# A change to a kernel

A Trainium2 kernel in raw Bass. Each change is traced through the code before it is run; then its result is given, and at the end why.

## The inputs

The reference program's inputs, by name, type and shape:

~~~text
x: float32 [6250, 128]
src: int32 [100000]
dst: int32 [100000]
L0_gnn_W: float32 [128, 128]
L0_gnn_att_src: float32 [8, 16]
L0_gnn_att_dst: float32 [8, 16]
L0_gnn_bias: float32 [128]
L0_gnn_bn_gamma: float32 [128]
L0_gnn_bn_beta: float32 [128]
L1_gnn_W: float32 [128, 128]
L1_gnn_b: float32 [128]
L1_gnn_gamma: float32 [128]
L1_gnn_beta: float32 [128]
L2_gnn_W_pre: float32 [256, 128]
L2_gnn_b_pre: float32 [128]
L2_gnn_W_post: float32 [1664, 128]
L2_gnn_b_post: float32 [128]
L2_gnn_W_lin: float32 [128, 128]
L2_gnn_b_lin: float32 [128]
L2_gnn_gamma: float32 [128]
L2_gnn_beta: float32 [128]
L3_gnn_W_l: float32 [128, 128]
L3_gnn_b_l: float32 [128]
L3_gnn_W_r: float32 [128, 128]
L3_gnn_b_r: float32 [128]
L3_gnn_att: float32 [128]
L3_gnn_bias: float32 [128]
~~~

## The kernel

This version passes the check below. Parts that the changes do not touch are left out, as marked.

~~~python
import concourse.bass as bass
from concourse import mybir
from contextlib import ExitStack
import math
F32, I32, BF16 = mybir.dt.float32, mybir.dt.int32, mybir.dt.bfloat16
ALU, ACT, AX = mybir.AluOpType, mybir.ActivationFunctionType, mybir.AxisListType
P = 128
D = 128
N = 6250
E = 100000
TILES = -(-N // P)
LAST = N - (TILES - 1) * P
# ... lines 13 to 15 left out
GROUP = 8
GROUPS = -(-(CHUNKS + TILES - 1) // GROUP)
STEPS = GROUPS * GROUP
IT = -(-(STEPS + GROUP) // P)
SPAD = IT * P
SLOTS = GROUP * P
BIG = 1e38
HEADS, HF = 8, 16
LN_EPS = BN_EPS = STD_EPS = 1e-5
# ... lines 25 to 29 left out
PICKS = -(-CHUNKS // GROUP)
PICKED = PICKS * GROUP
RING = 16
SETTLED = 12
COUNTED = GROUP
# ... lines 35 to 45 left out
    sb("eye", [P, P], F32)
    sb("iota_row", [P, P], F32)
    sb("iota_col", [P, 1], F32)
    sb("ones", [P, P], F32)
    sb("mhalf", [P, P], F32)
    sb("loc", [P, SPAD], F32)
    sb("src_idx", [P, SPAD], I32)
    sb("chunk_src", [P, PICKED], I32)
    sb("rows", [65, SPAD], I32)
# ... lines 55 to 58 left out
    sb("X", [P, TILES, D], F32)
# ... lines 60 to 73 left out
    for name, shape, dt in (
        ("step_rows", (CHUNKS + 2, 2 * P), I32),
        ("keys", (P + SPAD * P + P,), F32),
        ("row_loc", (SPAD * P,), BF16),
        ("row_start", (SPAD * P,), BF16),
        ("row_end", (SPAD * P,), BF16),
# ... lines 80 to 90 left out
def wait(eng, sem, value):
    if isinstance(value, int) and value <= 0:
        return
    eng.wait_ge(sem, value)
# ... lines 95 to 119 left out
def load_tiles(nc, engine, row, lo, n, top=TILES - 1):
    _, vals = nc.values_load_multi_w_load_instructions(
        row[0:1, bass.ds(lo, n)], engines=[engine], min_val=0, max_val=top,
        skip_runtime_bounds_check_because="the row is clamped to the last tile when it is built")
    return vals
def load_slots(nc, engine, g, lo):
    _, vals = nc.values_load_multi_w_load_instructions(
        g["slot_row"][:, bass.ds(lo, GROUP)], engines=[engine], min_val=0, max_val=RING * GROUP - 1,
        skip_runtime_bounds_check_because="the row holds the low bits of the chunks' numbers")
    return vals
def load_picks(nc, engine, g, k):
    _, vals = nc.values_load_multi_w_load_instructions(
        g["pick_row"][:, 4 * k:4 * k + 4], engines=[engine], min_val=16 * GROUP, max_val=16 * GROUP * GROUPS)
# ... lines 133 to 148 left out
def build_steps(nc, g, x, src, dst, w, H0, XPA, lo_f, hi_f):
    with ExitStack() as ctx:
        def sb(name, shape, dt):
            return ctx.enter_context(nc.sbuf_tensor(name, shape, dt))
        sem = Semaphores(nc, g, "")
        CN = 3
        NCN = -(-TILES // CN)
        XCN = 4
        NC0 = D + 2 * HEADS
        RT = 2 * CN
        NRT = -(-TILES // RT)
# ... lines 160 to 168 left out
        before = sb("before", [P, IT, SPAD], BF16)
        ones_bf = sb("ones_bf", [P, P], BF16)
        tile_f = sb("tile_f", [1, SPAD], F32)
        chunk_f = sb("chunk_f", [P, IT], F32)
# ... lines 173 to 175 left out
        ef = sb("ef", [P, IT, 2 * P], F32)
        locp = sb("locp", [P, IT, P], F32)
        v = sb("v", [P, IT, P], F32)
        v2 = sb("v2", [P, IT, P], F32)
        key = sb("key", [P, IT, P], F32)
# ... lines 181 to 183 left out
        b_loc = sb("b_loc", [P, IT, P], BF16)
        b_start = sb("b_start", [P, IT, P], BF16)
        b_end = sb("b_end", [P, IT, P], BF16)
        b_first = sb("b_first", [P, IT, P], BF16)
        carried = sb("carried", [P, IT], F32)
        carried_own = sb("carried_own", [P, IT], F32)
        by_chunk = sb("by_chunk", [P, IT, P], I32)
        by_chunk_f = sb("by_chunk_f", [P, IT, P], F32)
        slots = sb("slots", [33, SPAD], I32)
        ready = sb("ready", [65, 4, GROUPS], I32)
        raw = sb("raw", [SRC_ROWS, SRC_COLS], I32)
        part = ints[0:SRC_ROWS, 0:SRC_COLS]
        row_stats = sb("row_stats", [P, TILES, 6], F32)
        row_mv = sb("row_mv", [P, TILES, 2], F32)
        rstd = sb("rstd", [P, TILES], F32)
        nmr = sb("nmr", [P, TILES], F32)
        HT = sb("HT", [P, 2, CN * P], F32)
        ps_c = ctx.enter_context(nc.psum_tensor("ps_c", [P, 2, 512], F32))
# ... lines 202 to 207 stand in the diff
        first_of = sb("first_of", [P, HEADS], F32)
        own_head = sb("own_head", [P, HEADS], F32)
        AB = sb("AB", [P, 2 * HEADS], F32)
        first_loads = [
            (g["W0"][:, 0:D], w["L0_gnn_W"]),
            (att01[:, 0:1], w["L0_gnn_att_src"].rearrange("h (f o) -> (h f) o", o=1)),
            (att01[:, 1:2], w["L0_gnn_att_dst"].rearrange("h (f o) -> (h f) o", o=1)),
# ... lines 215 to 225 left out
        ] + [(g["norms"][:, i:i + 1], w[name].unsqueeze(1)) for i, name in enumerate((
            "L0_gnn_bn_gamma", "L0_gnn_bn_beta", "L1_gnn_gamma", "L1_gnn_beta", "L2_gnn_gamma", "L2_gnn_beta"))]
        consts = sem("consts")
# ... lines 229 to 233 left out
        ab_done = sem("ab_done")
        setup = sem("setup")
# ... lines 236 to 238 left out
        v_done = sem("v_done")
        first_step = sem("first_step")
        counted = sem("counted")
# ... lines 242 to 244 left out
        rows_out = sem("rows_out")
        turned = sem("turned")
        raw_in = sem("raw_in")
        by_chunk_in = sem("by_chunk_in")
        readied = sem("readied")
        split = sem("split")
        x_in = [sem(f"x_in{c}") for c in range(5)]
        first_in = sem("first_in")
        n_stats = sem("n_stats")
        n_var = sem("n_var")
        n_scaled = sem("n_scaled")
        n_root = sem("n_root")
        n_shift = sem("n_shift")
        n_rows = sem("n_rows")
        n_turned = sem("n_turned")
        n_ht = sem("n_ht")
# ... lines 261 to 266 stand in the diff
            return min((j + 1) * CN, TILES) - j * CN
        def root_tiles(i):
            return slice(i * RT, min((i + 1) * RT, TILES))
        with nc.Block() as block:
            @block.gpsimd
            def _(pool):
                pool.memset(g["eye"][:], 0.0).then_inc(setup, 1)
                pool.memset(g["ones"][:], 1.0).then_inc(setup, 1)
                pool.memset(ones_bf[:], 1.0).then_inc(setup, 1)
                pool.memset(g["mhalf"][:], -0.5).then_inc(setup, 1)
                pool.memset(tail[:, 0:P], 0).then_inc(setup, 1)
                pool.memset(tail[:, P:2 * P], -1).then_inc(setup, 1)
                pool.memset(last_dst[:], 0).then_inc(setup, 1)
                pool.memset(padrow[:], -1.0).then_inc(setup, 1)
                pool.memset(g["X"][:, TILES - 1, :], 0.0).then_inc(setup, 1)
                pool.memset(by_chunk[:, IT - 1, :], 0).then_inc(setup, 1)
                pool.iota(ints[:], pattern=[[1, SPAD]], base=0, channel_multiplier=0).then_inc(setup, 1)
                pool.iota(intp[:], pattern=[[P, IT]], base=0, channel_multiplier=1).then_inc(setup, 1)
# ... lines 285 to 302 stand in the diff
                sp.dma_start(raw[:], src.rearrange("(p c) -> p c", p=SRC_ROWS)).then_inc(raw_in, 16)
                sp.dma_start(g["step_rows"][0:FULL, 0:P],
                             src[0:FULL * P].rearrange("(c e) -> c e", e=P)).then_inc(copied, 16)
                sp.dma_start(g["step_rows"][0:FULL, P:2 * P],
                             dst[0:FULL * P].rearrange("(c e) -> c e", e=P)).then_inc(copied, 16)
                sp.wait_ge(setup, 12)
                sp.dma_start(tail[0:1, 0:TAIL], src[FULL * P:E].unsqueeze(0)).then_inc(tail_in, 16)
# ... lines 310 to 312 left out
                sp.dma_start(last_dst[:, 0:whole],
                             lasts[0:whole * P, :].rearrange("(k p) o -> p (k o)", p=P),
                             allow_slow_non_contiguous=True).then_inc(last_in, 16)
                sp.dma_start(last_dst[0:FULL - whole * P, whole:whole + 1],
                             lasts[whole * P:FULL, :], allow_slow_non_contiguous=True).then_inc(last_in, 16)
                sp.dma_start(last_dst[FULL - whole * P:CHUNKS - whole * P, whole:whole + 1],
# ... lines 319 to 330 stand in the diff
                sp.dma_start(by_chunk[FULL - whole * P:CHUNKS - whole * P, whole, 0:TAIL], src[FULL * P:E].unsqueeze(0)).then_inc(by_chunk_in, 16)
                body = g["keys"][P:P + SPAD * P].rearrange("(k p e) -> p k e", p=P, e=P)
                sp.wait_ge(v_done, 14)
                sp.dma_start(body, key[:]).then_inc(keys_out, 16)
                sp.dma_start(g["keys"][0:P].unsqueeze(0), padrow[:]).then_inc(keys_out, 16)
                sp.dma_start(g["keys"][P + SPAD * P:2 * P + SPAD * P].unsqueeze(0), padrow[:]).then_inc(keys_out, 16)
                sp.wait_ge(keys_out, 48)
# ... lines 338 to 357 stand in the diff
                    act.wait_ge(n_shift, j // 2 + 1)
                    for t in range(own_tiles(j).start, own_tiles(j).stop):
                        ins = nc.scalar.activation(H0[:, t, :], g["X"][:, t, :], ACT.Relu, bias=nmr[:, t:t + 1], scale=rstd[:, t:t + 1])
                    ins.then_inc(n_rows, 1)
                def columns_of(j):
# ... lines 363 to 369 stand in the diff
                act.wait_ge(w_turned, 1)
                nc.scalar.copy(WT[:], ps_t[:, 0, 0:P]).then_inc(wt_in, 1)
                act.wait_ge(w_product, 1)
                nc.scalar.copy(g["W0"][:, D:NC0], ps_t[:, 2, 0:2 * HEADS]).then_inc(w_done, 1)
                for j in range(NCN + 2):
                    if j < NCN:
                        rows_of(j)
                    if 0 <= j - 1 < NCN:
# ... lines 378 to 383 left out
            def _(dve):
                V = nc.vector
                n = [0]
                def step(ins):
                    n[0] += 1
                    ins.then_inc(v_done, 1)
                def then(ins):
                    step(ins)
                    dve.wait_ge(v_done, n[0])
                dve.wait_ge(setup, 12)
                def tell_apart():
                    dve.wait_ge(raw_in, 16)
                    V.tensor_single_scalar(part, raw[:], P - 1, op=ALU.bitwise_and).then_inc(split, 1)
# ... lines 397 to 399 left out
                    V.tensor_single_scalar(part, raw[:], 7, op=ALU.logical_shift_right).then_inc(split, 1)
                    dve.wait_ge(split, 3)
                    V.tensor_copy(hi_f[:], part).then_inc(split, 1)
                def row_statistics(i):
                    dve.wait_ge(x_in[root_tiles(i).start // (XCN * CN)], 16)
                    for t in range(root_tiles(i).start, root_tiles(i).stop):
                        ins = V.bn_stats(row_stats[:, t, :], g["X"][:, t, :])
                    ins.then_inc(n_stats, 1)
                    dve.wait_ge(n_stats, i + 1)
                    for t in range(root_tiles(i).start, root_tiles(i).stop):
                        ins = V.bn_aggr(row_mv[:, t, :], row_stats[:, t, :])
                    ins.then_inc(n_var, 1)
                def row_shift(i):
                    dve.wait_ge(n_root, i + 1)
                    V.scalar_tensor_tensor(nmr[:, root_tiles(i)], row_mv[:, root_tiles(i), 0], -1.0, rstd[:, root_tiles(i)],
                                           ALU.mult, ALU.mult).then_inc(n_shift, 1)
                V.tensor_copy(g["iota_row"][:], ints[:, 0:P]).then_inc(consts, 1)
                V.tensor_copy(iota_s[:], ints[:]).then_inc(consts, 1)
# ... lines 418 to 424 stand in the diff
                then(V.tensor_scalar(big[:], iota_p[:], float(CHUNKS), 1e6, ALU.is_ge, ALU.mult))
                then(V.tensor_tensor(fin[:], fin[:], big[:], ALU.max))
# ... lines 427 to 435 stand in the diff
                    cols = slice(h * HALF, (h + 1) * HALF)
                    ins = V.tensor_tensor(tile_f[:, cols], iota_s[0:1, cols], ps_c[0:1, h, 0:HALF], ALU.subtract)
                then(ins)
                for h in range(2):
                    ins = V.tensor_copy(slots[32:33, h * HALF:(h + 1) * HALF], ps_c[32:33, h, 0:HALF])
                then(ins)
                V.tensor_scalar(g["tile_row"][:], tile_f[:], float(TILES - 1), None, ALU.min).then_inc(consts, 1)
                last_chunks = ps_c[64:65, :, 0:HALF].rearrange("o h (k s) -> o h k s", s=GROUP)[:, :, :, GROUP - 1]
                for r in range(4):
                    for h, width in enumerate((HALF // GROUP, GROUPS - HALF // GROUP)):
# ... lines 446 to 483 stand in the diff
                V.scalar_tensor_tensor(carried_own[:], key[:, :, 0], 0.0, carried[:], ALU.is_gt, ALU.mult).then_inc(first_step, 1)
# ... lines 485 to 538 stand in the diff
                    wait(pe, n_xpa, j - 1)
                    for u in range(own_width(j)):
                        ins = nc.tensor.matmul((ps_p, ps_o)[j % 2][:, u * NC0:(u + 1) * NC0], HT[:, j % 2, u * P:(u + 1) * P],
# ... lines 542 to 568 stand in the diff
class ResidualNorm:
    def __init__(self, nc, g, ctx, name, norm, ch, products, rows_ring, residual=True):
        self.nc, self.g, self.ch, self.residual = nc, g, ch, residual
        self.n = -(-TILES // ch)
        self.R = rows_ring
        def sb(n, shape, dt=F32):
            return ctx.enter_context(nc.sbuf_tensor(name + n, shape, dt))
        self.sem = sem = Semaphores(nc, g, name)
# ... lines 577 to 585 left out
        self.rstd = sb("rstd", [P, TILES])
        self.nmr = sb("nmr", [P, TILES])
        self.H = sb("H", [P, rows_ring, ch, D])
        self.TB = ctx.enter_context(nc.psum_tensor(name + "TB", [P, 2, 512], F32))
        self.TP = None
        if products:
            self.HT = sb("HT", [P, 2, ch, P])
            self.TP = ctx.enter_context(nc.psum_tensor(name + "TP", [P, 2, 512], F32))
# ... lines 594 to 603 left out
        self.x_in = sem("x_in")
# ... lines 605 to 607 left out
        self.root = sem("root")
# ... lines 609 to 617 left out
    def tiles(self, j):
        return slice(j * self.ch, min((j + 1) * self.ch, TILES))
    def width(self, j):
        return min((j + 1) * self.ch, TILES) - j * self.ch
    def cols(self, j):
        return slice(j * self.ch * P, min((j + 1) * self.ch, TILES) * P)
    def columns_in(self, act, j, bias):
        act.wait_ge(self.ut_turned, j + 1)
        self.nc.scalar.activation(self.UT[:, self.cols(j)], self.TB[:, j % 2, 0:self.width(j) * P], ACT.Identity,
                                  bias=bias).then_inc(self.ut_in, 1)
    def column_stats(self, dve, j):
        lo = j * self.ch * P
        dve.wait_ge(self.ut_in, j + 1)
        self.nc.vector.bn_stats(self.cs[:, j, :], self.UT[:, lo:min(N, lo + self.ch * P)]).then_inc(self.col_stats, 1)
    def column_scale(self, dve):
        V = self.nc.vector
# ... lines 634 to 641 left out
    def column_root(self, pool):
# ... lines 643 to 645 left out
        pool.tensor_tensor(self.ccol[:], self.ccol[:], self.g["mhalf"][:, 0:1], ALU.pow).then_inc(self.col_root, 1)
    def apply(self, act, j):
        act.wait_ge(self.col_ready, 1)
        cols = self.UT[:, self.cols(j)]
        self.nc.scalar.activation(cols, cols, ACT.Relu, bias=self.shf[:], scale=self.scl[:]).then_inc(self.applied, 1)
    def back(self, pe, j, rows=None):
        pe.wait_ge(self.applied, j + 1)
        wait(pe, self.x_in, j - 1)
        for u in range(self.width(j)):
            t = j * self.ch + u
            out, column = self.TB[:, j % 2, u * P:(u + 1) * P], self.UT[:, t * P:(t + 1) * P]
            if rows is None:
                ins = self.nc.tensor.transpose(out, column, self.g["eye"][:])
            else:
                self.nc.tensor.matmul(out, column, self.g["eye"][:], start=True, stop=False)
                ins = self.nc.tensor.matmul(out, self.g["eye"][:], rows[:, t, :], start=False, stop=True)
        ins.then_inc(self.tb_done, 1)
    def add(self, dve, j):
        X = self.g["X"][:, self.tiles(j), :].rearrange("p t d -> p (t d)")
        dve.wait_ge(self.tb_done, j + 1)
        self.nc.vector.tensor_tensor(X, self.TB[:, j % 2, 0:self.width(j) * P], X, ALU.add).then_inc(self.x_in, 1)
    def statistics(self, dve, j):
        V = self.nc.vector
        t0 = j * self.ch
        dve.wait_ge(self.x_in, j + 1)
# ... lines 671 to 677 left out
    def row_root(self, pool, j):
        rstd = self.rstd[:, self.tiles(j)]
        pool.wait_ge(self.row_var, j + 1)
        pool.tensor_scalar(rstd, self.mv[:, self.tiles(j), 1], 1.0, LN_EPS, ALU.mult, ALU.add).then_inc(self.scaled, 1)
        pool.wait_ge(self.scaled, j + 1)
        pool.tensor_tensor(rstd, rstd, self.g["mhalf"][:, 0:self.width(j)], ALU.pow).then_inc(self.root, 1)
    def shift(self, dve, j):
        dve.wait_ge(self.root, j + 1)
# ... lines 686 to 705 left out
            ins = pool.tensor_scalar(self.H[:, j % self.R, u, :], self.g["X"][:, t, :], self.rstd[:, t:t + 1], self.nmr[:, t:t + 1],
                                     ALU.mult, ALU.add)
        ins.then_inc(self.h_done, 1)
    def add_rows(self, pool, j):
        X = self.g["X"][:, self.tiles(j), :]
        pool.wait_ge(self.h_done, j + 1)
        pool.tensor_tensor(X, X, self.H[:, j % self.R, 0:self.width(j), :], ALU.add).then_inc(self.xh_done, 1)
# ... lines 713 to 719 left out
            ins = self.nc.tensor.transpose(self.TP[:, j % 2, u * P:(u + 1) * P], self.H[:, j % self.R, u, :], self.g["eye"][:])
# ... lines 721 to 728 left out
class Count:
    def __init__(self, eng, sem, before):
        self.eng, self.sem, self.n = eng, sem, before
    def then(self, ins):
        ins.then_inc(self.sem, 1)
        self.n = self.n + 1
        self.eng.wait_ge(self.sem, self.n)
def gather_step(g, pool, table, out, step, gathered):
    pool.indirect_dma_start(out=out, out_offset=None, in_=table,
                            in_offset=bass.IndirectOffsetOnAxis(ap=g["src_idx"][:, step:step + 1], axis=0)).then_inc(gathered, 16)
# ... lines 739 to 741 left out
def gat_pass(nc, g, table, XPA, ACC, lo_f, hi_f):
# ... lines 743 to 745 left out
    ROWS = GROUP * heads
    CHANGES = GROUP + 2
    with ExitStack() as ctx:
        def sb(n, shape, dt=F32):
            return ctx.enter_context(nc.sbuf_tensor("e_" + n, shape, dt))
        def ps(n, shape):
            return ctx.enter_context(nc.psum_tensor("e_" + n, shape, F32))
        sem = Semaphores(nc, g, "e_")
# ... lines 754 to 788 left out
        ET = ps("ET", [P, 512])
# ... lines 790 to 794 left out
        before, beyond = ET[0:ROWS, 192:193], ET[0:ROWS, 200:201]
# ... lines 796 to 843 left out
        counted = sem("counted")
# ... lines 845 to 848 left out
        with nc.Block() as block:
# ... lines 850 to 861 left out
            def _(sp):
                clear_retired(g, sp)
                def body(k, i, b):
                    c = b % 2
                    wait(sp, st_done, k - 1)
                    sp.dma_start(LR[:, c, :], g["row_loc"][bass.ds(k * SLOTS, SLOTS)].partition_broadcast(P)).then_inc(locrow_in[c], 16)
# ... lines 868 to 877 left out
            def _(act):
                def node_slots(k, i, b):
# ... lines 880 to 882 left out
                    nc.scalar.activation(SQ[:], LR[:, c, :], ACT.Square, bias=g["iota_col"][:], scale=-1.0).then_inc(sq_done, 1)
# ... lines 884 to 886 left out
                def squares(k, b, steps):
                    if steps[0] == 0:
                        nc.scalar.copy(LOC[:, b, :], g["loc"][:, bass.ds(k * GROUP, GROUP)]).then_inc(loc_in, 1)
# ... lines 890 to 897 left out
                def weights(k, b):
# ... lines 899 to 901 left out
                    nc.scalar.copy(weight, RH[:, b % 2, :, D:WC]).then_inc(p_done, 1)
# ... lines 903 to 929 left out
            def _(dve):
# ... lines 931 to 934 left out
                V.tensor_copy(iota_rep[:], g["iota_row"][0:SRC_ROWS, :].unsqueeze(2).to_broadcast([SRC_ROWS, P, COUNTED])).then_inc(numbered, 1)
# ... lines 936 to 941 left out
                V.tensor_scalar(has[:], g["loc_end"][:], 0.0, None, ALU.is_ge).then_inc(start, 1)
# ... lines 943 to 946 left out
                for h in range(2):
                    cols = slice(h * STEPS // 2, (h + 1) * STEPS // 2)
                    ins = V.tensor_tensor(apart[:, cols], g["loc"][0:1, cols], OUT[0:1, h, 0:STEPS // 2], ALU.not_equal)
                ins.then_inc(start, 1)
                V.tensor_scalar(others[:], OUT[:, 2, 0:GROUPS], g["iota_col"][:], None, ALU.not_equal).then_inc(start, 1)
# ... lines 952 to 957 left out
                def edge_scores(k, i, b):
                    dve.wait_ge(gathered[b], base[b] + 16 * GROUP * (i + 1))
                    dve.wait_ge(dp_done, k + 1)
                    V.tensor_reduce(out=Z[:], in_=dp.rearrange("p s c h -> p s h c"), op=ALU.add, axis=AX.X).then_inc(summed, 1)
# ... lines 962 to 985 left out
                def maxima(k, b):
                    p = b % 2
                    dve.wait_ge(columns_done, k + 1)
                    V.scalar_tensor_tensor(running[:], MF[:, p, :], before, running[:], ALU.add, ALU.max).then_inc(joined, 1)
# ... lines 990 to 1015 left out
                def rescale(k, tiles):
                    dve.wait_ge(r_done, k + 1)
                    dve.wait_ge(acc_done, CHANGES * k + 1)
                    for cols in (slice(0, D), slice(D, WC)):
                        rows = ACC[:, bass.ds(tiles[0], 1), cols].rearrange("p o (h f) -> p (o h) f", h=heads)
# ... lines 1021 to 1029 left out
                def sources_apart(k):
                    wait(dve, counted, k)
                    cols = bass.ds(k * COUNTED, COUNTED)
# ... lines 1033 to 1079 left out
                    nc.tensor.transpose(scores, SC[:, b % 2].rearrange("p h s -> p (h s)"), g["eye"][:]).then_inc(et_done, 1)
# ... lines 1081 to 1088 left out
                    nc.tensor.transpose(before, state_f[:], g["eye"][0:1, 0:1])
                    nc.tensor.transpose(beyond, state_b[:], g["eye"][0:1, 0:1]).then_inc(columns_done, 1)
                def turn_maxima(k):
                    wait_alone(pe, cm_done, k + 1, stood)
                    nc.tensor.transpose(SB[:, 0:ROWS], CM[:], g["eye"][0:ROWS, 0:ROWS]).then_inc(stab_done, 1)
# ... lines 1094 to 1108 left out
                    nc.tensor.matmul(OUT[0:1, h, 0:STEPS // 2], g["eye"][:, P - 1:P], g["loc"][:, h * STEPS // 2:(h + 1) * STEPS // 2],
                                     start=True, stop=True)
# ... lines 1111 to 1148 left out
def gatv2_pass(nc, g, table, minus_xr, ACC, att):
    AC = D + 1
    HALF = GROUP // 2
    with ExitStack() as ctx:
        def sb(n, shape, dt=F32):
            return ctx.enter_context(nc.sbuf_tensor("v_" + n, shape, dt))
        sem = Semaphores(nc, g, "v_")
# ... lines 1156 to 1168 left out
        cols = sb("cols", [P, GROUP])
# ... lines 1170 to 1185 left out
        ROWS = ctx.enter_context(nc.psum_tensor("v_ROWS", [P, 512], F32))
# ... lines 1187 to 1189 left out
        last_row, before = ROWS[0:1, 160:160 + GROUP], ROWS[0:GROUP, 192:193]
# ... lines 1191 to 1304 left out
                V.tensor_copy(nodes, g["iota_row"][:]).then_inc(start, 1)
# ... lines 1306 to 1316 left out
                    ins = V.tensor_scalar(others[:, h * SPAD // 2:(h + 1) * SPAD // 2], OUT[:, h, 0:SPAD // 2], g["iota_col"][:], None,
                                          ALU.not_equal)
# ... lines 1319 to 1337 left out
                    V.tensor_tensor(S[:, b % 2], *onehot_rows(nodes, g["loc"], k), ALU.is_equal).then_inc(s_done, 1)
# ... lines 1339 to 1421 left out
                        ins = nc.tensor.transpose(GT[:, s * P:(s + 1) * P], G[:, b, s, 1:D + 1], g["eye"][:])
# ... lines 1423 to 1431 left out
                    nc.tensor.transpose(scores, cols[:], g["eye"][:]).then_inc(sc_done, 1)
                def last_of_steps(k):
                    wait_alone(pe, running_done, k + 1, stood)
                    nc.tensor.transpose(last_row, running[:, P - 1:P], g["eye"][0:GROUP, 0:GROUP]).then_inc(last_done, 1)
                def before_steps(k, b):
                    wait_alone(pe, state_done, k + 1, stood)
                    nc.tensor.transpose(before, state[:, GROUP * b:GROUP * (b + 1)], g["eye"][0:1, 0:1]).then_inc(before_done, 1)
# ... lines 1439 to 1442 left out
                    nc.tensor.matmul(factors, fac[:].to_broadcast([GROUP, P]), g["eye"][0:GROUP, 0:GROUP], start=True, stop=True)
                    wait_alone(pe, pr_done, k + 1, stood)
                    nc.tensor.transpose(weights, PR[:], g["eye"][0:GROUP, 0:GROUP]).then_inc(weights_done, 1)
# ... lines 1446 to 1494 left out
def sum_pass(nc, g, table, ACC, w):
# ... lines 1496 to 1499 left out
    with ExitStack() as ctx:
        sem = Semaphores(nc, g, name)
# ... lines 1502 to 1527 left out
        with nc.Block() as block:
# ... lines 1529 to 1577 left out
                V.tensor_copy(NODES[:], g["iota_row"][:]).then_inc(nodes_in, 1)
# ... lines 1579 to 1581 left out
                    V.tensor_tensor(S[:, b], *onehot_rows(NODES, g["loc"], k), ALU.is_equal).then_inc(s_done, 1)
# ... lines 1583 to 1588 left out
            def _(pe):
# ... lines 1590 to 1606 left out
                def body(k, i, b):
                    slots = load_slots(nc, mybir.EngineType.PE, g, k * GROUP)
# ... lines 1609 to 1617 left out
def moments_pass(nc, g, table, extremes, ACC):
# ... lines 1619 to 1621 left out
    with ExitStack() as ctx:
        def sb(n, shape, dt=F32):
            return ctx.enter_context(nc.sbuf_tensor(name + n, shape, dt))
        sem = Semaphores(nc, g, name)
# ... lines 1626 to 1669 left out
        with nc.Block() as block:
# ... lines 1671 to 1679 left out
            def _(sp):
                clear_retired(g, sp)
                rows = extremes.rearrange("(s p) c -> p s c", p=P)
# ... lines 1683 to 1756 left out
                    V.tensor_scalar(not_later[:], g["iota_row"][:], g["iota_col"][:], None, ALU.is_ge)
# ... lines 1758 to 1799 left out
                        ins = nc.tensor.transpose(GT[:, s * P:(s + 1) * P], G[:, b, s, :], g["eye"][:])
# ... lines 1801 to 1846 left out
def gat_to_gcn(nc, g, ACC, XPA, H0):
    with ExitStack() as ctx:
        def sb(n, shape):
            return ctx.enter_context(nc.sbuf_tensor("f0_" + n, shape, F32))
        st = ResidualNorm(nc, g, ctx, "r0_", 0, CH, False, 4)
        sem = st.sem
# ... lines 1853 to 1871 left out
        with nc.Block() as block:
# ... lines 1873 to 1888 left out
            def _(sp):
                clear_retired(g, sp)
                rows = g["tab1"].rearrange("(t p) d -> p t d", p=P)
# ... lines 1892 to 1916 left out
                        nc.tensor.matmul(out, ACC[:, t, 0:D], g["eye"][:], start=True, stop=False)
                        ins = nc.tensor.matmul(out, XPA[:, t, 0:D], g["eye"][:], start=False, stop=True)
# ... lines 1919 to 1957 left out
def gcn_to_pna(nc, g, ACC):
    with ExitStack() as ctx:
        def sb(n, shape, dt=F32):
            return ctx.enter_context(nc.sbuf_tensor("f1_" + n, shape, dt))
        st = ResidualNorm(nc, g, ctx, "r1_", 1, CH, True, 4)
        sem = st.sem
# ... lines 1964 to 1969 left out
        counted = sem("counted")
# ... lines 1971 to 1976 left out
        with nc.Block() as block:
# ... lines 1978 to 1982 left out
                    pool.tensor_tensor(rs, rs, g["mhalf"][:, 0:st.width(j)], ALU.pow).then_inc(rs_root, 1)
# ... lines 1984 to 2029 left out
                            ins = nc.tensor.transpose(st.TP[:, j % 2, u * P:(u + 1) * P], ACC[:, j * CH + u, 0:D], g["eye"][:])
# ... lines 2031 to 2053 left out
            def _(dve):
# ... lines 2055 to 2057 left out
                for j in range(st.n + 3):
                    if j < st.n:
                        rows = ACC[:, st.tiles(j), 0:D]
# ... lines 2061 to 2078 left out
def pna_to_gatv2(nc, g, ACC, XR):
    CP = 3
    RING = 5
    PARTS = 13
    URING = 3
    with ExitStack() as ctx:
        def sb(n, shape, dt=F32):
            return ctx.enter_context(nc.sbuf_tensor("f2_" + n, shape, dt))
        st = ResidualNorm(nc, g, ctx, "r2_", 2, CP, True, 3, residual=False)
        sem = st.sem
# ... lines 2089 to 2125 left out
        with nc.Block() as block:
# ... lines 2127 to 2142 left out
            def _(sp):
# ... lines 2144 to 2153 left out
                rows = g["tab3"].rearrange("(t p) d -> p t d", p=P)
# ... lines 2155 to 2159 left out
            def _(act):
# ... lines 2161 to 2164 left out
                def root(j):
                    act.wait_ge(clipped, j + 1)
                    nc.scalar.activation(sq[:, st.tiles(j), :], sq[:, st.tiles(j), :], ACT.Sqrt).then_inc(rooted, 1)
# ... lines 2168 to 2218 left out
                        ins = nc.tensor.transpose(st.TP[:, t % 2, a * P:(a + 1) * P], part, g["eye"][:])
# ... lines 2220 to 2236 left out
                    nc.tensor.transpose(st.TB[:, j % 2, u * P:(u + 1) * P], U[:, t % URING], g["eye"][:]).then_inc(u_turned, 1)
# ... lines 2238 to 2334 left out
def layer_gat(nc, g, w):
    with ExitStack() as ctx:
        g["loc_end"] = ctx.enter_context(nc.sbuf_tensor("loc_end", [P, SPAD], F32))
        H0 = ctx.enter_context(nc.sbuf_tensor("H0", [P, TILES, D], F32))
# ... lines 2339 to 2342 left out
        ACC = ctx.enter_context(nc.sbuf_tensor("ACC0", [P, TILES, D + 2 * HEADS], F32))
        gat_pass(nc, g, g["tab0"], XPA, ACC, lo_f, hi_f)
        gat_to_gcn(nc, g, ACC, XPA, H0)
def layer_gcn(nc, g, w):
    with ExitStack() as ctx:
        ACC = ctx.enter_context(nc.sbuf_tensor("ACC1", [P, TILES, D + 1], F32))
        sum_pass(nc, g, g["tab1"], ACC, w)
        gcn_to_pna(nc, g, ACC)
def layer_pna(nc, g, XR):
    with ExitStack() as ctx:
        ACC = ctx.enter_context(nc.sbuf_tensor("ACC2", [P, TILES, 2 * D], F32))
        moments_pass(nc, g, g["tab2"], g["ends2"], ACC)
        pna_to_gatv2(nc, g, ACC, XR)
def layer_gatv2(nc, g, XR, out):
    with ExitStack() as ctx:
        sem = Semaphores(nc, g, "z_")
        ACC = ctx.enter_context(nc.sbuf_tensor("ACC3", [P, TILES, D + 1], F32))
# ... lines 2360 to 2370 left out
        with nc.Block() as block:
# ... lines 2372 to 2384 left out
                    V.scalar_tensor_tensor(g["X"][:, tl, :], ACC[:, tl, 1:D + 1], 0.0, g["X"][:, tl, :], ALU.max, ALU.add).then_inc(out_rows, 1)
# ... lines 2386 to 2404 left out
                    pool.tensor_tensor(g["X"][:, tl, :], g["X"][:, tl, :], ACC[:, tl, 1:D + 1], ALU.add).then_inc(other_rows, 1)
# ... lines 2406 to 2413 left out
            def _(sp):
                whole = (TILES - 1) * P
                rows = out[0:whole, :].rearrange("(t p) d -> p t d", p=P)
# ... lines 2417 to 2427 left out
def gnn_kernel(nc, w, out):
    with ExitStack() as ctx:
# ... lines 2430 to 2432 left out
        with nc.sbuf_tensor("XR3n", [P, TILES, D], F32) as XR:
# ... lines 2434 to 2453 left out
~~~

## The check

Each version is built for the chip and then run in the instruction-level simulator with its race detector on. The run must end, and the outputs must be finite and agree with the reference within bounds. A version can fail by a data race, a semaphore race, a deadlock, NaN or inf, wrong values, a read of memory that it has not written, or a refusal by the build. The simulator fills memory that was never written with NaN and refuses most reads of bytes that still belong to an earlier tile.

## Change 1, to the kernel above

~~~diff
--- before.py
+++ after.py
@@ -202,6 +202,7 @@
         ps_p = ctx.enter_context(nc.psum_tensor("ps_p", [P, 512], F32))
         ps_t = ctx.enter_context(nc.psum_tensor("ps_t", [P, 3, 512], F32))
         ps_o = ctx.enter_context(nc.psum_tensor("ps_o", [P, 512], F32))
+        ps_n = ctx.enter_context(nc.psum_tensor("ps_n", [P, IT], F32))
         HALF = SPAD // 2
         WT = sb("WT", [P, P], F32)
         att01 = sb("att01", [P, 2], F32)
@@ -261,6 +262,11 @@
         n_product = sem("n_product")
         n_xpa = sem("n_xpa")
         tab_out = sem("tab_out")
+        edges_turned = sem("edges_turned")
+        edges_taken = sem("edges_taken")
+        ends_turned = sem("ends_turned")
+        ends_taken = sem("ends_taken")
+        EARLY = 4
         def own_tiles(j):
             return slice(j * CN, min((j + 1) * CN, TILES))
         def own_width(j):
@@ -285,18 +291,22 @@
                 pool.wait_ge(setup, 12)
                 pool.affine_select(out=g["eye"][:], in_=g["eye"][:], compare_op=ALU.not_equal, fill=1.0,
                                    base=0, pattern=[[-1, P]], channel_multiplier=1).then_inc(consts, 1)
+                def root(i):
+                    rows = rstd[:, root_tiles(i)]
+                    pool.wait_ge(n_var, i + 1)
+                    pool.tensor_scalar(rows, row_mv[:, root_tiles(i), 1], 1.0, LN_EPS, ALU.mult, ALU.add).then_inc(n_scaled, 1)
+                    pool.wait_ge(n_scaled, i + 1)
+                    pool.tensor_tensor(rows, rows, g["mhalf"][:, 0:rows.shape[1]], ALU.pow).then_inc(n_root, 1)
+                for i in range(EARLY):
+                    root(i)
                 pool.wait_ge(copied, 16 * 3)
                 pool.wait_ge(v_done, 7)
                 for k in range(IT):
                     pool.indirect_dma_start(
                         out=edges[:, k, :], out_offset=None, in_=g["step_rows"][:, :],
                         in_offset=bass.IndirectOffsetOnAxis(ap=chunk_i[:, k:k + 1], axis=0)).then_inc(gathered, 16)
-                for i in range(NRT):
-                    rows = rstd[:, root_tiles(i)]
-                    pool.wait_ge(n_var, i + 1)
-                    pool.tensor_scalar(rows, row_mv[:, root_tiles(i), 1], 1.0, LN_EPS, ALU.mult, ALU.add).then_inc(n_scaled, 1)
-                    pool.wait_ge(n_scaled, i + 1)
-                    pool.tensor_tensor(rows, rows, g["mhalf"][:, 0:rows.shape[1]], ALU.pow).then_inc(n_root, 1)
+                for i in range(EARLY, NRT):
+                    root(i)
             @block.sync
             def _(sp):
                 clear_retired(g, sp)
@@ -319,12 +329,6 @@
                              dst[E - 1:E].unsqueeze(0)).then_inc(last_in, 16)
                 sp.wait_ge(tail_in, 32)
                 sp.dma_start(g["step_rows"][FULL:FULL + 3, :], tail[:]).then_inc(copied, 16)
-                whole_tiles = (TILES - 1) * P
-                rows = x[0:whole_tiles, :].rearrange("(t p) d -> p t d", p=P)
-                for c in range(4):
-                    piece = slice(c * XCN * CN, (c + 1) * XCN * CN)
-                    sp.dma_start(g["X"][:, piece, :], rows[:, piece, :]).then_inc(x_in[c], 16)
-                sp.dma_start(g["X"][0:LAST, TILES - 1, :], x[whole_tiles:N, :]).then_inc(x_in[4], 16)
                 sp.dma_start(by_chunk[:, 0:whole, :], src[0:whole * P * P].rearrange("(k p e) -> p k e", p=P, e=P)).then_inc(by_chunk_in, 16)
                 sp.dma_start(by_chunk[0:FULL - whole * P, whole, :],
                              src[whole * P * P:FULL * P].rearrange("(p e) -> p e", e=P)).then_inc(by_chunk_in, 16)
@@ -338,20 +342,33 @@
                 sp.dma_start(kprev[:], g["keys"][P - 1:P - 1 + SPAD * P].rearrange("(k p e) -> p k e", p=P, e=P)).then_inc(near_in, 16)
                 sp.dma_start(knext[:], g["keys"][P + 1:P + 1 + SPAD * P].rearrange("(k p e) -> p k e", p=P, e=P)).then_inc(near_in, 16)
                 table = g["tab0"].rearrange("(t p) d -> p t d", p=P)
+                def store_row(row, tile):
+                    sp.dma_start(g[row].rearrange("(k p e) -> p k e", p=P, e=P), tile[:]).then_inc(rows_out, 16)
                 for j in range(NCN):
-                    if j == NCN - 4:
-                        sp.wait_ge(v_done, 20)
-                        sp.wait_ge(first_step, 5)
-                        for row, tile in (("row_loc", b_loc), ("row_start", b_start), ("row_end", b_end), ("row_first", b_first)):
-                            sp.dma_start(g[row].rearrange("(k p e) -> p k e", p=P, e=P), tile[:]).then_inc(rows_out, 16)
                     sp.wait_ge(n_xpa, j + 1)
                     sp.dma_start(table[:, own_tiles(j), :], XPA[:, own_tiles(j), 0:D + HEADS]).then_inc(tab_out, 16)
+                    if j == NCN - 4:
+                        sp.wait_ge(v_done, 15)
+                        store_row("row_loc", b_loc)
+                sp.wait_ge(first_step, 5)
+                store_row("row_first", b_first)
+                sp.wait_ge(v_done, 17)
+                store_row("row_start", b_start)
+                sp.wait_ge(v_done, 19)
+                store_row("row_end", b_end)
                 sp.wait_ge(rows_out, 64)
                 sp.wait_ge(tab_out, 16 * NCN)
             @block.scalar
             def _(act):
                 for tile, weight in first_loads:
                     act.dma_start(tile, weight).then_inc(first_in, 16)
+                whole_tiles = (TILES - 1) * P
+                rows = x[0:whole_tiles, :].rearrange("(t p) d -> p t d", p=P)
+                for c in range(4):
+                    piece = slice(c * XCN * CN, (c + 1) * XCN * CN)
+                    act.dma_start(g["X"][:, piece, :], rows[:, piece, :]).then_inc(x_in[c], 16)
+                act.wait_ge(setup, 12)
+                act.dma_start(g["X"][0:LAST, TILES - 1, :], x[whole_tiles:N, :]).then_inc(x_in[4], 16)
                 for tile, weight in weight_loads:
                     act.dma_start(tile, weight).then_inc(weights_in, 16)
                 def rows_of(j):
@@ -363,7 +380,7 @@
                     act.wait_ge(n_turned, j + 1)
                     wait(act, n_product, j - 1)
                     cols = slice(0, own_width(j) * P)
-                    nc.scalar.copy(HT[:, j % 2, cols], ps_c[:, j % 2, cols]).then_inc(n_ht, 1)
+                    nc.scalar.copy(HT[:, j % 2, cols], ps_t[:, j % 2, cols]).then_inc(n_ht, 1)
                 def products_of(j):
                     act.wait_ge(n_product, j + 1)
                     nc.scalar.copy(XPA[:, own_tiles(j), :], (ps_p, ps_o)[j % 2][:, 0:own_width(j) * NC0].rearrange("p (u n) -> p u n", n=NC0)).then_inc(n_xpa, 1)
@@ -418,7 +435,19 @@
                 V.tensor_copy(iota_p[:], intp[:]).then_inc(consts, 1)
                 V.tensor_copy(g["iota_col"][:], intp[:, 0:1]).then_inc(consts, 1)
                 dve.wait_ge(consts, 5)
+                dve.wait_ge(first_in, 16 * len(first_loads))
+                V.tensor_scalar(first_of[:], g["iota_row"][:, 0:HEADS], -float(HF), g["iota_col"][:], ALU.mult, ALU.add).then_inc(ab_done, 1)
+                dve.wait_ge(ab_done, 1)
+                V.tensor_scalar(own_head[:], first_of[:], 0.0, None, ALU.is_ge).then_inc(ab_done, 1)
+                dve.wait_ge(ab_done, 2)
+                V.scalar_tensor_tensor(own_head[:], first_of[:], float(HF), own_head[:], ALU.is_lt, ALU.mult).then_inc(ab_done, 1)
+                dve.wait_ge(ab_done, 3)
+                V.tensor_scalar(AB[:, 0:HEADS], own_head[:], att01[:, 0:1], None, ALU.mult)
+                V.tensor_scalar(AB[:, HEADS:2 * HEADS], own_head[:], att01[:, 1:2], None, ALU.mult).then_inc(ab_done, 1)
                 tell_apart()
+                row_statistics(0)
+                row_statistics(1)
+                row_shift(0)
                 dve.wait_ge(last_in, 48)
                 then(V.tensor_single_scalar(itmp[:], last_dst[:], 7, op=ALU.logical_shift_right))
                 then(V.tensor_tensor(fin[:], itmp[:], iota_p[:], ALU.add))
@@ -427,9 +456,14 @@
                 for k in range(IT):
                     ins = V.tensor_scalar(before[:, k, :], iota_s[:], fin[:, k:k + 1], None, ALU.is_gt)
                 step(ins)
+                row_shift(1)
+                row_statistics(2)
+                row_statistics(3)
+                row_shift(2)
                 dve.wait_ge(counted, 1)
-                then(V.tensor_copy(chunk_f[:], ps_p[:, 0:IT]))
+                then(V.tensor_copy(chunk_f[:], ps_n[:]))
                 then(V.tensor_copy(chunk_i[:], chunk_f[:]))
+                row_shift(3)
                 then(V.tensor_tensor(tile_c[:], iota_p[:], chunk_f[:], ALU.subtract))
                 then(V.tensor_scalar(tile_c[:], tile_c[:], float(TILES - 1), float(P), ALU.min, ALU.mult))
                 for h in range(2):
@@ -446,38 +480,42 @@
                         lo = h * (HALF // GROUP)
                         ins = V.tensor_scalar(ready[64:65, r, lo:lo + width], last_chunks[:, h, 0:width], float(GROUP * (4 - r)), None, ALU.add)
                 ins.then_inc(readied, 1)
-                dve.wait_ge(first_in, 16 * len(first_loads))
-                V.tensor_scalar(first_of[:], g["iota_row"][:, 0:HEADS], -float(HF), g["iota_col"][:], ALU.mult, ALU.add).then_inc(ab_done, 1)
-                dve.wait_ge(ab_done, 1)
-                V.tensor_scalar(own_head[:], first_of[:], 0.0, None, ALU.is_ge).then_inc(ab_done, 1)
-                dve.wait_ge(ab_done, 2)
-                V.scalar_tensor_tensor(own_head[:], first_of[:], float(HF), own_head[:], ALU.is_lt, ALU.mult).then_inc(ab_done, 1)
-                dve.wait_ge(ab_done, 3)
-                V.tensor_scalar(AB[:, 0:HEADS], own_head[:], att01[:, 0:1], None, ALU.mult)
-                V.tensor_scalar(AB[:, HEADS:2 * HEADS], own_head[:], att01[:, 1:2], None, ALU.mult).then_inc(ab_done, 1)
-                for i in range(2):
-                    row_statistics(i)
-                row_shift(0)
+                row_statistics(4)
+                dve.wait_ge(readied, 1)
+                V.tensor_single_scalar(g["slot_row"], slots[32:33, :], RING * GROUP - 1, op=ALU.bitwise_and).then_inc(readied, 1)
+                V.tensor_scalar(g["pick_row"].rearrange("o (k r) -> o r k", r=4), ready[64:65], 5, 7,
+                                ALU.logical_shift_right, ALU.logical_shift_left).then_inc(readied, 1)
+                dve.wait_ge(by_chunk_in, 16 * 3)
+                V.tensor_copy(by_chunk_f[:], by_chunk[:]).then_inc(readied, 1)
                 dve.wait_ge(gathered, 16 * IT)
                 then(V.tensor_copy(ef[:], edges[:]))
-                row_shift(1)
-                row_statistics(2)
+                row_shift(4)
+                row_statistics(5)
                 V_tile = tile_c[:].unsqueeze(2).to_broadcast([P, IT, P])
                 V.tensor_tensor(locp[:], ef[:, :, P:2 * P], V_tile, ALU.subtract).then_inc(turned, 1)
                 dve.wait_ge(turned, 1)
                 V.tensor_scalar(v[:], locp[:], 0.0, None, ALU.is_ge).then_inc(turned, 1)
                 dve.wait_ge(turned, 2)
                 V.scalar_tensor_tensor(v2[:], locp[:], float(P), v[:], ALU.is_lt, ALU.mult).then_inc(turned, 1)
-                row_shift(2)
+                row_shift(5)
                 dve.wait_ge(turned, 3)
                 then(V.scalar_tensor_tensor(locp[:], locp[:], 1.0, v2[:], ALU.add, ALU.mult))
                 step(V.scalar_tensor_tensor(key[:], ef[:, :, P:2 * P], 1.0, v2[:], ALU.add, ALU.mult))
-                row_statistics(3)
+                row_statistics(6)
                 step(V.tensor_scalar(b_loc[:], locp[:], -1.0, None, ALU.add))
-                row_shift(3)
-                row_statistics(4)
-                row_statistics(5)
-                row_shift(4)
+                row_statistics(7)
+                row_shift(6)
+                row_statistics(8)
+                row_shift(7)
+                row_shift(8)
+                def cols(k):
+                    return slice(k * P, (k + 1) * P)
+                for k in range(IT):
+                    dve.wait_ge(edges_turned, k + 1)
+                    wide = slice(k * P, min((k + 1) * P, PICKED))
+                    V.tensor_copy(g["src_idx"][:, cols(k)], ps_c[:, k % 2, P:2 * P])
+                    V.tensor_scalar(g["loc"][:, cols(k)], ps_c[:, k % 2, 0:P], -1.0, None, ALU.add)
+                    V.tensor_copy(g["chunk_src"][:, wide], ps_c[:, k % 2, 2 * P:2 * P + wide.stop - wide.start]).then_inc(edges_taken, 1)
                 dve.wait_ge(near_in, 32)
                 V.tensor_tensor(carried[:], key[:, :, 0], kprev[:, :, 0], ALU.is_equal).then_inc(first_step, 1)
                 dve.wait_ge(first_step, 1)
@@ -485,54 +523,38 @@
                 V.tensor_tensor(v[:], key[:], key[:, :, 0:1].to_broadcast([P, IT, P]), ALU.is_equal).then_inc(first_step, 1)
                 dve.wait_ge(first_step, 3)
                 V.tensor_tensor(v[:], v[:], carried_own[:].unsqueeze(2).to_broadcast([P, IT, P]), ALU.mult).then_inc(first_step, 1)
-                row_shift(5)
-                row_statistics(6)
                 dve.wait_ge(first_step, 4)
                 V.tensor_scalar(b_first[:], v[:], -1.0, BIG, ALU.add, ALU.mult).then_inc(first_step, 1)
                 dve.wait_ge(first_step, 5)
                 then(V.tensor_tensor(v[:], key[:], kprev[:], ALU.not_equal))
                 step(V.tensor_scalar(b_start[:], v[:], -BIG, None, ALU.mult))
-                row_shift(6)
-                row_statistics(7)
-                row_statistics(8)
                 then(V.tensor_tensor(v2[:], key[:], knext[:], ALU.not_equal))
                 step(V.tensor_scalar(b_end[:], v2[:], -BIG, None, ALU.mult))
-                row_shift(7)
-                row_shift(8)
-                dve.wait_ge(readied, 1)
-                V.tensor_single_scalar(g["slot_row"], slots[32:33, :], RING * GROUP - 1, op=ALU.bitwise_and).then_inc(readied, 1)
-                V.tensor_scalar(g["pick_row"].rearrange("o (k r) -> o r k", r=4), ready[64:65], 5, 7,
-                                ALU.logical_shift_right, ALU.logical_shift_left).then_inc(readied, 1)
-                dve.wait_ge(by_chunk_in, 16 * 3)
-                V.tensor_copy(by_chunk_f[:], by_chunk[:]).then_inc(readied, 1)
                 then(V.tensor_tensor(key[:], locp[:], v2[:], ALU.mult))
                 for k in range(IT):
-                    dve.wait_ge(counted, 2 + k)
-                    cols = slice(k * P, (k + 1) * P)
-                    V.tensor_scalar(g["loc"][:, cols], ps_t[:, k % 2, 0:P], -1.0, None, ALU.add)
-                    V.tensor_scalar(g["loc_end"][:, cols], ps_t[:, k % 2, P:2 * P], -1.0, None, ALU.add)
-                    wide = slice(k * P, min((k + 1) * P, PICKED))
-                    V.tensor_copy(g["src_idx"][:, cols], ps_t[:, k % 2, 2 * P:3 * P])
-                    ins = V.tensor_copy(g["chunk_src"][:, wide], ps_t[:, k % 2, 3 * P:3 * P + wide.stop - wide.start])
-                    then(ins)
+                    dve.wait_ge(ends_turned, k + 1)
+                    V.tensor_scalar(g["loc_end"][:, cols(k)], ps_c[:, k % 2, 3 * P:4 * P], -1.0, None, ALU.add).then_inc(ends_taken, 1)
+                dve.wait_ge(ends_taken, IT)
+                dve.wait_ge(edges_taken, IT)
                 dve.wait_ge(split, 4)
             @block.tensor
             def _(pe):
-                pe.wait_ge(v_done, 5)
-                for h in range(2):
-                    for k in range(IT):
-                        nc.tensor.matmul(ps_c[:, h, 0:HALF], ones_bf[:], before[:, k, h * HALF:(h + 1) * HALF],
-                                         start=(k == 0), stop=(k == IT - 1))
-                for s in range(IT):
-                    for k in range(IT):
-                        ins = nc.tensor.matmul(ps_p[:, s:s + 1], before[:, k, s * P:(s + 1) * P], ones_bf[:, 0:1],
-                                               start=(k == 0), stop=(k == IT - 1))
-                ins.then_inc(counted, 1)
+                def count_chunks():
+                    pe.wait_ge(v_done, 5)
+                    for h in range(2):
+                        for k in range(IT):
+                            nc.tensor.matmul(ps_c[:, h, 0:HALF], ones_bf[:], before[:, k, h * HALF:(h + 1) * HALF],
+                                             start=(k == 0), stop=(k == IT - 1))
+                    for s in range(IT):
+                        for k in range(IT):
+                            ins = nc.tensor.matmul(ps_n[:, s:s + 1], before[:, k, s * P:(s + 1) * P], ones_bf[:, 0:1],
+                                                   start=(k == 0), stop=(k == IT - 1))
+                    ins.then_inc(counted, 1)
                 def turn_rows(j):
                     pe.wait_ge(n_rows, j + 1)
                     wait(pe, n_ht, j - 1)
                     for u in range(own_width(j)):
-                        ins = nc.tensor.transpose(ps_c[:, j % 2, u * P:(u + 1) * P], H0[:, j * CN + u, :], g["eye"][:])
+                        ins = nc.tensor.transpose(ps_t[:, j % 2, u * P:(u + 1) * P], H0[:, j * CN + u, :], g["eye"][:])
                     ins.then_inc(n_turned, 1)
                 def project(j):
                     pe.wait_ge(n_ht, j + 1)
@@ -542,27 +564,38 @@
                                                g["W0"][:], start=True, stop=True)
                     ins.then_inc(n_product, 1)
                 pe.wait_ge(first_in, 16 * len(first_loads))
-                pe.wait_ge(consts, 6)
+                pe.wait_ge(consts, 5)
                 nc.tensor.transpose(ps_t[:, 0, 0:P], g["W0"][:, 0:D], g["eye"][:]).then_inc(w_turned, 1)
                 pe.wait_ge(ab_done, 4)
                 pe.wait_ge(wt_in, 1)
                 nc.tensor.matmul(ps_t[:, 2, 0:2 * HEADS], WT[:], AB[:], start=True, stop=True).then_inc(w_product, 1)
                 pe.wait_ge(w_done, 1)
-                pe.wait_ge(readied, 1)
+                def turn_edges(k):
+                    wait(pe, edges_taken, k - 1)
+                    for j, m in enumerate((locp[:, k, :], ef[:, k, 0:P], by_chunk_f[:, k, :])):
+                        ins = nc.tensor.transpose(ps_c[:, k % 2, j * P:(j + 1) * P], m, g["eye"][:])
+                    ins.then_inc(edges_turned, 1)
+                def turn_ends(k):
+                    wait(pe, ends_taken, k - 1)
+                    nc.tensor.transpose(ps_c[:, k % 2, 3 * P:4 * P], key[:, k, :], g["eye"][:]).then_inc(ends_turned, 1)
                 for j in range(NCN + 1):
                     if j < NCN:
                         turn_rows(j)
                     if j >= 1:
                         project(j - 1)
+                    if j == 1:
+                        count_chunks()
+                    if 10 <= j < 14:
+                        if j == 10:
+                            pe.wait_ge(v_done, 13)
+                            pe.wait_ge(readied, 4)
+                        for k in range(2 * (j - 10), min(2 * (j - 9), IT)):
+                            turn_edges(k)
                 pe.wait_ge(v_done, 20)
-                pe.wait_ge(readied, 4)
+                pe.wait_ge(edges_taken, IT)
                 for k in range(IT):
-                    if k >= 2:
-                        pe.wait_ge(v_done, 20 + k - 1)
-                    for j, m in enumerate((locp[:, k, :], key[:, k, :], ef[:, k, 0:P], by_chunk_f[:, k, :])):
-                        ins = nc.tensor.transpose(ps_t[:, k % 2, j * P:(j + 1) * P], m, g["eye"][:])
-                    ins.then_inc(counted, 1)
-                pe.wait_ge(v_done, 20 + IT)
+                    turn_ends(k)
+                pe.wait_ge(ends_taken, IT)
         sem.retire()
 def per_feature(v, tiles=TILES):
     return v.unsqueeze(1).to_broadcast([P, tiles, v.shape[1]])
~~~

### Trace

**Step 1. Hunks in order.**
- New PSUM tensor `ps_n [P, IT]`.
- New semaphores `edges_turned`, `edges_taken`, `ends_turned`, `ends_taken`, and `EARLY = 4`.
- Pool: `root(0..3)` before the gathers, `root(4..8)` after.
- SP: the x loads leave. The four row stores go out at separate points, with waits `v_done` 15, `first_step` 5, `v_done` 17 and 19.
- ACT: gains the x loads with a `setup` wait. `HT` is copied from `ps_t` instead of `ps_c`.
- DVE: the `AB` build, row statistics and shifts, and the slot/pick/`by_chunk_f` work move earlier. `chunk_f` reads `ps_n`. The final loop splits into an edges loop and an ends loop on `ps_c`.
- PE: counting goes inside the tile loop at `j == 1`, `consts` 6 becomes 5, row turns go to `ps_t`, and edge turns run at j = 10..13.

**Step 2. Sizes and PSUM.** CHUNKS = 782, TILES = 49, GROUPS = ceil(830/8) = 104, STEPS = 832, IT = ceil(840/128) = 7, SPAD = 896, HALF = 448, PICKED = 784. NCN = 17, RT = 6, NRT = 9. The printed PSUM tensors take 2 + 1 + 3 + 1 = 7 banks, and `ps_n` adds 28 bytes at the start of the eighth. The Trainium skill gives eight banks of 2 KiB, so they fit. Lines 160 to 168 are left out and may hold other names; nothing printed shows another PSUM tensor there.

**Step 3. The x loads on ACT.** Do the first four pieces race with the Pool memset? They write tiles 0..47, and the memset writes `X[:, TILES - 1, :]`, tile 48: disjoint. The tile 48 load follows `act.wait_ge(setup, 12)`. The readers use `x_in[start // 12]`: i = 0 and 1 use 0, i = 2 and 3 use 1, i = 7 (start 42) uses 3, i = 8 (start 48) uses 4. Each semaphore has one DMA and the wait is for 16. Rows 106..127 of tile 48 hold the memset's zeros.

**Step 4. `consts` 5 on PE.** Could 5 be met without `eye`? The increments are Pool's affine_select, DVE's `iota_row`, `iota_s`, `iota_p`, `iota_col`, and much later `tile_row`. The sixth comes after `dve.wait_ge(consts, 5)`, so the first five are necessarily those named. PE needs only `eye` and `W0`; `W0` has the `first_in` wait.

**Step 5. Numbering of `v_done`.** itmp 1, fin 2, big 3, fin 4, before 5, chunk_f 6, chunk_i 7, tile_c 8 and 9, tile_f 10, slots 11, ef 12, locp 13, key 14, b_loc 15, v 16, b_start 17, v2 18, b_end 19, key 20. The waits agree: Pool 7 for `chunk_i`, SP 14 for `key`, 15 for `b_loc`, 17 for `b_start`, 19 for `b_end`, PE 13 for `locp` and 20 for the last `key`. `b_first` is `first_step` 5. No printed wait above 20 remains.

**Step 6. Can the statistics lock against Pool?** DVE does statistics 0 and 1 and then `row_shift(0)`, which needs `n_root` 1; `root(0)` needs `n_var` 1. Then `v_done` 5, `row_shift(1)`, statistics 2 and 3, `row_shift(2)`: `root(2)` needs `n_var` 3, already given. `root(3)` needs `n_var` 4, also given before DVE waits for `counted`. Pool then waits for `v_done` 7, given before `row_shift(3)`, whose `n_root` 4 is done by then. After the gathers `root(4)` needs `n_var` 5, and `row_statistics(4)` stands before `dve.wait_ge(gathered, 16 * IT)`. Statistics 5 precedes shift 5, 6 and 7 precede shift 6, and 8 precedes shifts 7 and 8. Every wait has its producer ahead of it.

**Step 7. Does counting at `j == 1` close a cycle?** Before it PE needs `ab_done` 4, `wt_in`, `w_done`, `n_rows` 1 and 2, and `n_ht` 1. ACT's `rows_of(0)` and `rows_of(1)` both need `n_shift` 0//2+1 = 1//2+1 = 1, from `row_shift(0)`, which DVE passes before any wait on PE. `AB` was moved ahead of that too. ACT then runs `columns_of(0)` on `n_turned` 1. PE's project(0) follows, then `v_done` 5, which does not depend on PE. `counted` reaches 1 and DVE goes on.

**Step 8. `ps_t` as the row-turn buffer.** The transposed weight sits in bank 0 and the product in bank 2. ACT reads bank 0 before `wt_in` and bank 2 before `w_done`; PE awaits both before `turn_rows(0)`. `turn_rows(2)` writes bank 0 after `n_ht` 1, when ACT has read tile group 0; `turn_rows(16)` waits for 15, the reader of group 14. ACT reads exactly `own_width(j) * P` columns, 128 at j = 16. `ps_p` now serves project alone, since `chunk_f` reads `ps_n`.

**Step 9. `ps_c` from counts to edges.** Are the counts consumed before `turn_edges(0)` writes there? The readers are tile_f (`v_done` 10), slots (11) and the `ready` ops (`readied` 1). PE at j = 10 awaits `v_done` 13 and `readied` 4, covering all three. `readied` goes ready 1, slot_row 2, pick_row 3, by_chunk_f 4, all on DVE. Thus the removed PE wait on `readied` 1 is no longer needed: row turns do not touch `ps_c`.

**Step 10. Edge loop.** j = 10 gives k 0 and 1, j = 11 gives 2 and 3, j = 12 gives 4 and 5, j = 13 gives range(6, 7): seven in all. k = 2 awaits `edges_taken` 1, the reader of bank 0; k = 6 awaits 5, the reader of k = 4. That increment rides on the third DVE op, and the VectorE queue is strict FIFO as the Trainium skill's PSUM page says, with in-order starts behind it; a PE write to that bank follows the last read. The other bank is a different bank, so no collision. Widths: k = 6 gives `wide` 768..784, 16 columns. The operands `locp`, `ef` and `by_chunk_f` are final at 13, 12 and `readied` 4; the later `key` op only reads `locp`.

**Step 11. Waiting round the edge loop.** DVE enters it after `row_shift(8)`, so ACT's `n_shift` needs for j = 11..13 (6, 7, 7) are already met. ACT and PE can drain without DVE, apart from `edges_taken`, which DVE gives in turn. `near_in` comes from SP before its `n_xpa` loop. No loop forms.

**Step 12. Ends.** PE awaits `v_done` 20 and `edges_taken` 7, so all edge reads of both banks are over. `turn_ends(k)` writes columns 384..511, within the bank; k = 2 awaits `ends_taken` 1. The final `key` write comes after `near_in` 32, hence after SP's `keys_out` 48, so the store of the old `key` is finished.

**Step 13. SP and names.** SP's `v_done` 15 wait at j = 13 depends on nothing SP has yet to issue. `by_chunk` loads precede the `v_done` 14 wait, so DVE's early `by_chunk_in` 48 is met. `rows_out` totals 64 over four stores and `tab_out` 272. In DVE, `cols` becomes a function only after its use as a slice; the h loop is finished. `whole_tiles` is redefined on ACT, and no printed SP line still uses it.

**Step 14. Weighing.** No fault was met. The riskiest new access is `turn_edges` overwriting the counts in `ps_c`; `pe.wait_ge(readied, 4)` with `v_done` 13 closes it. What remains open is only unseen lines, such as another wait on `counted` or another PSUM tensor. The forecast is a pass.

Verdict before the run: it passes the check (chance of passing: 88 in 100).

### Result

The version passed the check. It also gave the right result on a Trainium2 chip.

## Why change 1 passed

A near version deadlocked:

~~~text
DeadlockException: Deadlock detected!
simulate(): machine quiescent with 21 timeline(s) still parked — deadlock:
  core 0 I-144: parked on SemWait { wait: SyncWait { sync_type: semaphore, id: 119, ant_name: Some("v_done"), wait_mode: sem_ge_imm, wait_value: Some(14), wait_reg: None }, receive_overhead_ns: 0 }
  core 0 I-225: parked on SemWait { wait: SyncWait { sync_type: semaphore, id: 110, ant_name: Some("w_turned"), wait_mode: sem_ge_imm, wait_value: Some(1), wait_reg: None }, receive_overhead_ns: 8 }
[cut]
~~~

From that version to this one:

~~~diff
--- before.py
+++ after.py
@@ -565,5 +565,5 @@
                     ins.then_inc(n_product, 1)
                 pe.wait_ge(first_in, 16 * len(first_loads))
-                pe.wait_ge(consts, 6)
+                pe.wait_ge(consts, 5)
                 nc.tensor.transpose(ps_t[:, 0, 0:P], g["W0"][:, 0:D], g["eye"][:]).then_inc(w_turned, 1)
                 pe.wait_ge(ab_done, 4)
~~~

The riskiest move puts counting inside the tile loop: `if j == 1:` then `count_chunks()`. PE must therefore reach the loop without anything that counting produces. `pe.wait_ge(consts, 5)` allows that. The five increments before `dve.wait_ge(consts, 5)` are Pool's `affine_select` of `g["eye"]` and DVE's copies to `iota_row`, `iota_s`, `iota_p` and `iota_col`. The sixth comes only from the `g["tile_row"]` op, which follows `dve.wait_ge(counted, 1)` and reads `tile_f`, built from the counts in `ps_c`.

With 6, PE waits for DVE's `tile_row`, while DVE waits for PE's `counted`, which stands after that wait. The near version differs only in this number. Its message fits: I-225 is parked on `w_turned` 1, likely ACT's wait for the transpose just behind PE's wait, and I-144 on `v_done` 14, likely SP's wait for `key`. The waits of PE and DVE themselves are in the cut part, so the message as printed does not name that pair; it follows from the printed code, and the one-line difference bears it out.

In the earlier passing kernel the count matmuls and `counted` stood before `pe.wait_ge(consts, 6)`, so 6 could be met. The rule comes from the code: an engine issues its waits in order, so a wait must not need its own later instruction.

The trace in hindsight. The forecast was right. Steps 4 and 7 decided it. Step 4 named the five increments and that `tile_row` is the sixth; step 7 walked PE up to `counted`. Neither said that the sixth hangs on the counts, so the reason the old 6 had to go was not drawn, and step 7's list of PE waits leaves `consts` out. Step 2 rested on a guess: CHUNKS stands in left-out lines. The doubt about a further PSUM tensor is settled, since the build took the kernel; so is the doubt about an unseen wait on `counted` that stops the run.

To carry over. When a producer block is moved later on an engine, check every wait between its old and new place, counting which increments of each semaphore depend on that block's output; a wait that needs one of them must drop below it or, where it can do without that increment, ask for a lower count, as `consts` 5 does here.
